# A change to a kernel

A Trainium2 kernel in raw Bass. Each change is traced through the code before it is run; then its result is given, and at the end why.

## The inputs

From the reference program:

~~~python
kernel_name = 'mk_gnn_ffn_d2_gnn_r16_4bb171'
~~~

The reference program's inputs, by name, type and shape:

~~~text
x: float32 [6250, 256]
src: int32 [100000]
dst: int32 [100000]
edge_attr_4: float32 [100000, 4]
edge_weight: float32 [100000]
L0_gnn_W1: float32 [256, 512]
L0_gnn_b1: float32 [512]
L0_gnn_W2: float32 [512, 256]
L0_gnn_b2: float32 [256]
L0_ffn_router_w: float32 [8, 256]
L0_ffn_w1: float32 [8, 256, 256]
L0_ffn_b1: float32 [8, 256]
L0_ffn_w2: float32 [8, 256, 256]
L0_ffn_b2: float32 [8, 256]
L1_gnn_mlp_w: float32 [5, 512, 256]
L1_gnn_mlp_b: float32 [5, 256]
L1_gnn_ew1: float32 [5, 1, 128]
L1_gnn_ew2: float32 [5, 3, 128]
L1_gnn_bn_g: float32 [5, 256]
L1_gnn_bn_b: float32 [5, 256]
L1_ffn_W_gat: float32 [256, 16]
L1_ffn_att_src: float32 [4, 4]
L1_ffn_att_dst: float32 [4, 4]
L1_ffn_b_gat: float32 [16]
L1_ffn_ln_gamma: float32 [16]
L1_ffn_ln_beta: float32 [16]
L1_ffn_W1: float32 [4, 256, 512]
L1_ffn_b1: float32 [4, 512]
L1_ffn_W2: float32 [4, 512, 256]
L1_ffn_b2: float32 [4, 256]
L1_ffn_edge_index: int32 [2, 65536]
~~~

## The kernel

This version passes the check below. Parts that the changes do not touch are left out, as marked.

~~~python
from contextlib import ExitStack
import concourse.bass as bass
from concourse import mybir
F32 = mybir.dt.float32
I32 = mybir.dt.int32
BF16 = mybir.dt.bfloat16
F16 = mybir.dt.float16
F32R = mybir.dt.float32r
ALU = mybir.AluOpType
ACT = mybir.ActivationFunctionType
AX = mybir.AxisListType
ds = bass.ds
P = 128
# ... lines 14 to 25 left out
NG = NT // GT
# ... lines 27 to 29 left out
S = 4
SU = S * U
AHEAD = SU - U
V = 8
LAYERS = 5
HEADS, XD = 4, 4
HX = HEADS * XD
# ... lines 37 to 40 left out
START = 1
TW = D + 4
AW = HEADS + HX
# ... lines 44 to 49 left out
NC2 = chunks_of(E2)
# ... lines 51 to 53 left out
RA, RC, RD = 3, 6, 2
HW_N, HG = 20, 2
# ... lines 56 to 59 left out
LQ = -(-(-(-(E1 - HW_N * E1 // NT) // P) + 1) // SU) * SU
# ... lines 61 to 63 left out
NQ = LQ + HQ
LP = -(-(LQ + NT - 1) // SU) * SU
# ... lines 66 to 85 left out
    def __call__(self, ins, wait=True):
# ... lines 87 to 90 left out
def hold(eng):
    eng.nop(nofuse=True)
# ... lines 93 to 108 left out
class Sort:
    def __init__(self, sp, sh, T, nchunks, key, rec, row, cw, one, cuts=(), keys=NT, win=None):
        parts, self.one, self.keys = P, one, keys
        self.sh, self.parts, self.T, self.nchunks = sh, parts, T, nchunks
# ... lines 113 to 125 left out
        self.after = sp.sb("after", [lanes, nchunks])
        self.sums = sp.ps("sums", [P, 512])
        self.earlier, self.all = self.sums[:, 0:keys], self.sums[:, apart:apart + keys]
# ... lines 129 to 133 left out
        self.link, self.summed, self.turned = sp.sem("link"), sp.sem("summed"), sp.sem("turned")
        self.after_done, self.winsum, self.rows_done = sp.sem("after_done"), sp.sem("winsum"), sp.sem("rows_done")
        self.part_done = sp.sem("part_done")
    def dve(self, nc, dve):
        sh, parts = self.sh, self.parts
# ... lines 139 to 147 left out
        before, keys = link.n, self.keys
        found = [m.bitcast(BF16)[:, 0:self.T] for m in self.mask]
        def counted(w, j):
            dve.wait_ge(self.link, START + before + w - 1)
            nc.vector.tensor_scalar(found[j], self.by16, sh.wincol[0:parts, ds(w, 1)], 0.0, ALU.is_equal, ALU.add,
                                    accum_out=self.count[:, ds(w, 1)]).then_inc(self.link, 1)
# ... lines 154 to 175 left out
    def _tables(self, nc, dve, link):
        sh = self.sh
        dve.wait_ge(self.turned, START + 1)
# ... lines 179 to 187 left out
        sh, parts, n_t, before = self.sh, self.parts, t1 - t0, link.n
# ... lines 189 to 228 left out
        sh, parts = self.sh, self.parts
# ... lines 230 to 233 left out
    def _tables_pe(self, nc, pe):
        sh = self.sh
        pe.wait_ge(self.ends_done, START + 1)
        nc.tensor.matmul(self.endps, self.ends[0:1, 1:NT + 1], sh.ones[0:1, 0:1], start=True,
                         stop=True).then_inc(self.turned, 1)
# ... lines 239 to 243 left out
class PackedSort(Sort):
# ... lines 245 to 264 left out
        self.total, self.before = sp.sb("total", [P, 1]), self.sums[:, self.spare + 8:self.spare + 9]
# ... lines 266 to 272 left out
        sh, row = self.sh, slice(PAIR_ROW, PAIR_ROW + 1)
# ... lines 274 to 310 left out
    def _tables(self, nc, dve, link):
        sh, keys, row = self.sh, self.keys, slice(PAIR_ROW, PAIR_ROW + 1)
        ends = self.ends[:, 1:keys + 1]
        last, cut, begin = (self.marks[:, n, :] for n in range(3))
# ... lines 315 to 333 left out
        dve.wait_ge(self.turned, START + 6)
# ... lines 335 to 377 left out
        nc.tensor.matmul(self.before, self.sh.below, self.total, start=True, stop=True).then_inc(self.ranked, 1)
        super().pe(nc, pe)
    def _tables_pe(self, nc, pe):
        sh = self.sh
        pe.wait_ge(self.marked, START + 1)
        for n, (k0, k1, *_) in enumerate(self.PARTS):
            for m in range(3):
                at = self.spare + n * 3 + m
                nc.tensor.matmul(self.sums[0:k1 - k0, at:at + 1], self.marks[0:1, m, k0:k1], sh.ones[0:1, 0:1],
                                 start=True, stop=True).then_inc(self.turned, 1)
        pe.wait_ge(self.after_done, START + 1)
        for step in range(2):
            if step:
                pe.wait_ge(self.rows_done, START + step)
# ... lines 392 to 448 left out
    def __init__(self, sp, sh, g, edges, cw, agg, agge=None, place=True, by=None):
        self.by = by
        self.sh, self.g, self.edges, self.cw, self.agg, self.agge = sh, g, edges, cw, agg, agge
        self.hot = [sp.sb(f"hot{s}", [P, U, P]) for s in range(S)] if place else None
        self.turns = g.turns
        self.hot_ready = sp.sem("hot_ready")
        self.bank = [sp.ps(f"bank{u}", [P, 512]) for u in range(U)]
# ... lines 456 to 515 left out
class PairAggregate(Aggregate):
# ... lines 517 to 543 left out
    def _matrices(self, nc, dve, l, i, s, edge_terms):
        dve.wait_ge(self.g.used, START + pairs_before(l) + i * SU + s * U)
        hold(dve)
        if edge_terms:
            windows = windows_of(nc, mybir.EngineType.DVE, self.cw, i * SU + s * U, U)
# ... lines 549 to 576 left out
    def act(self, nc, act, l, edge_terms, zero, before_set, after_set):
        for i in range(0, self.turns_in(l)):
            it = pairs_before(l) // SU + i
            land = numbers_of(nc, mybir.EngineType.Activation, self.land, i * S, S, NQ // U)
            for s in range(S):
# ... lines 582 to 586 left out
                for u, slot in enumerate(slots):
                    nc.scalar.copy(near[:, u, :], self.flat[:, ds(slot * TW, TW)]).then_inc(self.copied, 1)
# ... lines 589 to 596 left out
    def sp(self, nc, sp, l, edge_terms):
# ... lines 598 to 605 left out
        def give(i, s, done):
            sp.wait_ge(self.attr_made, done + START)
            hold(sp)
            sp.dma_start(self.raw[:, s * U:(s + 1) * U, :],
                         self.listed[:, ds(i * SU + s * U, U), :]).then_inc(self.raw_here[s], 16)
# ... lines 611 to 626 left out
class Blocks:
# ... lines 628 to 631 left out
        self.sh, self.table = sh, table
        self.windows, self.end = tables[:, PAIR_KEY:PAIR_KEY + HP], tables[:, PAIR_END:PAIR_END + HK]
# ... lines 634 to 639 left out
        self.bank = sp.ps("bank", [P, 2 * self.APART])
# ... lines 641 to 665 left out
    def pe(self, nc, pe):
        for n in range(0, HP, 4):
            for k, w in enumerate(numbers_of(nc, mybir.EngineType.PE, self.windows, n, 4, HK - 1)):
# ... lines 669 to 672 left out
                for b in range(0, GCODES, 512):
                    m = min(512, GCODES - b)
                    ins = nc.tensor.matmul(self.bank[:, ds((w & 1) * self.APART + b, m)], self.src_hot[j],
                                           self.cell_hot[j][:, b:b + m], start=False, stop=True,
                                           skip_group_check=True)
                ins.then_inc(self.paired, 1)
    def act(self, nc, act):
        act.wait_ge(self.zeroed, START + 1)
        act.wait_ge(self.ready, START + 1)
        for w in range(HK):
# ... lines 683 to 691 left out
            nc.scalar.copy(self.kept[w % 2], self.half(w % 2)).then_inc(self.taken, 1)
# ... lines 693 to 703 left out
class Dense:
# ... lines 705 to 707 left out
    QUARTERS, SLOTS, RING = 4, 3, 4
    PER = HW_N // QUARTERS
    LOADS = GROUPS * QUARTERS
    OWN_LAST = (NP // HW - 1) * 5 // 4
    LOAD, SPLIT, BLOCKS, FIRST, LAG = OWN_LAST + 3, OWN_LAST + 8, OWN_LAST + 14, OWN_LAST + 16, 2
    SETS = LP // U - FIRST
    CHUNKS = GROUPS * HW_N
    TABLE, SLOT, CHUNK = HW_N * 2 * D, SPAN * PER * P // 2, SPAN * P
    def __init__(self, sp, sh, rows, table, blocks, banks, at_of):
        tables = rows[PAIR_ROW:PAIR_ROW + 1, :].bitcast(I32)
        self.sh, self.table, self.blocks, self.bank = sh, table, blocks, banks
# ... lines 719 to 731 left out
        self.widened, self.spent = sp.sem("dense_widened"), sp.sem("dense_spent")
# ... lines 733 to 739 left out
    def load_table(self, nc, act, l, k0, n):
        windows = numbers_of(nc, mybir.EngineType.Activation, self.at, k0, n, NT - 1)
        for k, w in enumerate(windows):
            act.dma_start(self.halves[:, k0 + k, 1, :].bitcast(F32),
                          self.table[ds(w * P, P), 0:D]).then_inc(self.fresh_here, 16)
# ... lines 745 to 762 left out
    def widen(self, nc, act, l, i, s):
# ... lines 764 to 766 left out
        for c in self.of_set(k):
# ... lines 768 to 776 left out
            if at >= self.RING:
                act.wait_ge(self.spent, START + at - self.RING + 1)
            nc.scalar.copy(self.chunk[at % self.RING][:, 0:n * P].rearrange("p (w c) -> p w c", w=n),
                           self.slot[load % self.SLOTS][:, 0:n, m * P:(m + 1) * P]).then_inc(self.widened, 1)
    def pe(self, nc, pe, l, i, s):
# ... lines 782 to 784 left out
        for c in self.of_set(k):
# ... lines 786 to 797 left out
            ins.then_inc(self.spent, 1)
    def dve(self, nc, dve, l, i, s, settled):
# ... lines 800 to 813 left out
        for g in groups:
            n, at = self.width(g) * P, g * self.SPAN * P
            dve.wait_ge(self.spent, START + d * self.CHUNKS + (g + 1) * HW_N)
# ... lines 817 to 826 left out
class Grow:
    HB1, HB2, PRES, SLOTS1, SLOTS2, HIDS = 4, 2, 3, 3, 4, 4
    LEAD, COST1, COST2 = 64, 5.0, 1.76
    def __init__(self, sp, sh, spare, room, x0, both, x2, first, router, mixture):
        self.sh, self.tok, self.x0, self.both, self.x2 = sh, sh.agg, x0, both, x2
        self.first, self.router, self.mixture = first, router, mixture
        self.w1, self.w2 = sp.sb("w1", [P, XB, FB, self.HB2 * P]), sp.sb("w2", [P, XB * self.HB2, D])
# ... lines 834 to 866 left out
        self.xn_done, self.turned, self.kept = sp.sem("xn_done"), sp.sem("turned"), sp.sem("kept")
# ... lines 868 to 871 left out
    def sp(self, nc, sp):
        w1, b1, w2, b2 = self.first
        sp.dma_start(self.v1, w1.rearrange("(f p) h -> p f h", p=P)).then_inc(self.first_here, 16)
# ... lines 875 to 883 left out
        w1, b1, w2, b2 = self.mixture
# ... lines 885 to 887 left out
        for e in range(XB):
            sp.dma_start(self.w1[:, e], w1[e].rearrange("(f p) h -> p f h", p=P)).then_inc(self.expert_here[e], 16)
# ... lines 890 to 914 left out
    def pe(self, nc, pe):
        sh = self.sh
# ... lines 917 to 935 left out
        def turn(n):
# ... lines 937 to 942 left out
            ins.then_inc(self.turned, 1)
# ... lines 944 to 1024 left out
    def act(self, nc, act):
# ... lines 1026 to 1037 left out
        def keep(n):
            act.wait_ge(self.turned, START + n + 1)
# ... lines 1040 to 1102 left out
    def _normalise(self, nc, dve, k, x):
# ... lines 1104 to 1106 left out
        dve.wait_ge(self.turned, START + k * GT)
# ... lines 1108 to 1111 left out
    def dve(self, nc, dve):
# ... lines 1113 to 1152 left out
        for g in range(NG):
            acc, before = self.acc2[g % 3], self.acc2[(g - 1) % 3]
# ... lines 1155 to 1178 left out
class LastFfn:
# ... lines 1180 to 1183 left out
        self.acc, self.old = tiles[0:2], [tiles[2 + 2 * n:4 + 2 * n] for n in range(len(parts))]
        self.w1, self.w2 = sp.sb("w1", [P, FB, HB * P]), sp.sb("w2", [P, HB, D])
# ... lines 1186 to 1193 left out
    def sp_load(self, nc, sp):
        w1, b1, w2, b2 = self.d
        sp.dma_start(self.w1, w1.rearrange("(f p) h -> p f h", p=P)).then_inc(self.loaded, 16)
# ... lines 1197 to 1199 left out
    def sp(self, nc, sp):
        rows = self.out.shape[0] - (NG - 1) * GW
        whole, rest = rows // P, rows % P
        def load(g):
# ... lines 1204 to 1206 left out
            sp.dma_start(self.acc[j], group_rows(self.base, g)).then_inc(self.here[j], 16)
# ... lines 1208 to 1211 left out
        for g in range(NG - 1):
            sp.wait_ge(self.y_used, START + (g + 1) * GT)
            sp.dma_start(group_rows(self.out, g), self.acc[g % 2]).then_inc(self.stored[g % 2], 16)
# ... lines 1215 to 1218 left out
        sp.dma_start(self.out[at:at + whole * P, :].rearrange("(t p) d -> p t d", p=P),
                     self.acc[j][:, 0:whole, :]).then_inc(self.stored[j], 16)
        if rest:
            sp.dma_start(self.out[at + whole * P:at + rows, :],
                         self.acc[j][0:rest, whole, :]).then_inc(self.stored[j], 16)
        for k in range(2):
            sp.wait_ge(self.stored[k], (len(range(k, NG, 2)) + (1 if rest and k == j else 0)) * 16)
    def pe(self, nc, pe):
        HB = self.HB
# ... lines 1228 to 1265 left out
    def dve(self, nc, dve):
        terms = len(self.parts) + 1
        dve.wait_ge(self.loaded, 4 * 16)
        for g in range(NG):
            acc = self.acc[g % 2]
# ... lines 1271 to 1287 left out
class Norm:
    def __init__(self, sp, sh, src, normed=None, both=None, tok=None, head=None, head_out=None, add=None,
                 summed=None, depth=2):
        self.sh, self.src, self.normed, self.both, self.tok = sh, src, normed, both, tok
        self.head, self.head_out, self.add, self.summed = head, head_out, add, summed
# ... lines 1293 to 1301 left out
        self.turned, self.xn_done, self.out_done = sp.sem("turned"), sp.sem("xn_done"), sp.sem("out_done")
# ... lines 1303 to 1321 left out
    def sp(self, nc, sp):
# ... lines 1323 to 1344 left out
        def group(g, j, i, last):
            if self.depth == 2 and not last:
                load_next(g, j)
            store(g, j)
            if self.depth == 1 and not last:
                load_next(g, j)
# ... lines 1351 to 1353 left out
    PER = 3
    def dve(self, nc, dve):
        def group(g, j, i, last):
            x = self.x[j % self.depth]
            link = Chain(dve, self.link, g * self.PER)
            dve.wait_ge(self.here[j % self.depth], (i if self.depth == 2 else g) * 16 + 16)
            if self.add is not None:
                for t in range(GT):
                    dve.wait_ge(self.add_turned, START + g * GT + t + 1)
                    nc.vector.tensor_tensor(x[:, t, :], x[:, t, :], self.turn[t % 2][:, 0:D],
                                            ALU.add).then_inc(self.added[t % 2], 1)
                dve.wait_ge(self.added[0], START + (g + 1) * 4)
                dve.wait_ge(self.added[1], START + (g + 1) * 3)
            for t in range(GT):
                ins = nc.vector.bn_stats(self.stats[:, t, :], x[:, t, :])
            link(ins)
            hold(dve)
            for t in range(GT):
                ins = nc.vector.bn_aggr(self.mv[:, t, :], self.stats[:, t, :])
            link(ins)
            nc.vector.tensor_scalar(self.rstd, self.mv[:, :, 1], LN_EPS, None, ALU.add).then_inc(self.var_done, 1)
            dve.wait_ge(self.root_done, START + g + 1)
            link(nc.vector.reciprocal(self.rstd, self.rstd))
            if self.normed is not None or self.both is not None:
                dve.wait_ge(self.stored, START + g * (16 * self.stores))
            if self.tok is not None:
                dve.wait_ge(self.turned, START + g * GT)
            for t in range(GT):
                ins = nc.vector.tensor_scalar(self.xn[:, t, :], x[:, t, :], self.mv[:, t, 0:1],
                                              self.rstd[:, t:t + 1], ALU.subtract, ALU.mult)
                ins.then_inc(self.xn_done, 1)
            dve.wait_ge(self.xn_done, START + (g + 1) * GT)
            if self.both is not None:
                nc.vector.tensor_tensor(self.sum, x, self.xn, ALU.add).then_inc(self.out_done, 1)
            else:
                nc.vector.sem_inc(self.out_done, 1)
            if self.head is not None:
                dve.wait_ge(self.head_done, START + (g + 1) * GT)
                nc.vector.tensor_copy(self.head_out[:, ds(g * GT, GT), :],
                                      self.prod[:, 0:GT * 64].rearrange("p (t m) -> p t m", t=GT)[:, :, 0:self.M]
                                      ).then_inc(self.head_used, 1)
        self.groups(dve, group)
    def pe(self, nc, pe):
        if self.add is None and self.tok is None:
            return
        for g in range(0, NG):
# ... lines 1400 to 1416 left out
            for t in range(GT):
# ... lines 1418 to 1423 left out
                ins.then_inc(self.turned, 1)
# ... lines 1425 to 1428 left out
    def act(self, nc, act):
        for g in range(0, NG):
# ... lines 1431 to 1438 left out
            for t in range(GT if self.tok is not None else 0):
                j = t % 2
                act.wait_ge(self.turned, START + g * GT + t + 1)
                if self.head is not None:
                    act.wait_ge(self.head_done, START + g * GT)
                    nc.scalar.copy(self.slot[:, t, :], self.turn[2 + j][:, 0:D]).then_inc(self.slotted, 1)
                nc.scalar.copy(self.tok[:, :, ds((g * GT + t) * P, P)],
                               self.turn[2 + j][:, 0:D].rearrange("p (f n) -> p f n", f=FB)).then_inc(self.copied[j], 1)
class Degree:
    COLS = 16
    STEPS = -(-E1T // COLS)
    def __init__(self, sp, sh, win, rec, out):
        self.sh, self.win, self.rec, self.place, self.out = sh, win, rec, rec[:, :, 1], out
# ... lines 1452 to 1456 left out
        bank = sp.ps("bank", [P, 512])
# ... lines 1458 to 1461 left out
        self.dinv_done, self.turned = sp.sem("dinv_done"), sp.sem("turned")
# ... lines 1463 to 1465 left out
    def dve_end(self, nc, dve):
        sh = self.sh
        dve.wait_ge(self.counted, START + self.STEPS)
# ... lines 1469 to 1476 left out
        dve.wait_ge(self.turned, START + 1)
# ... lines 1478 to 1485 left out
    def pe_end(self, nc, pe):
        pe.wait_ge(self.dinv_done, START + 1)
        nc.tensor.transpose(self.col, self.dinv, self.sh.ident[0:NT, 0:NT]).then_inc(self.turned, 1)
# ... lines 1489 to 1536 left out
class Layers:
# ... lines 1538 to 1543 left out
        self.sh, self.scat, self.given, self.table = sh, scat, given, table
# ... lines 1545 to 1553 left out
        self.a.hot = [hots[:, s * U * P:(s + 1) * U * P].rearrange("p (u n) -> p u n", u=U) for s in range(S)]
# ... lines 1555 to 1596 left out
        sh = self.sh
# ... lines 1598 to 1655 left out
    def pe(self, nc, pe):
        sh = self.sh
# ... lines 1658 to 1676 left out
        def own(l, m):
            pe.wait_ge(self.own_added, START + self.own_base(l) + m)
            hold(pe)
            for o in range(FB):
                for kk in range(FB):
                    ins = nc.tensor.matmul(self.own[:, o, 0:HW], self.w[:, kk, o * P:(o + 1) * P],
                                           sh.h[:, kk, ds(m * HW, HW)], start=(kk == 0),
                                           stop=(l == 0 and kk == FB - 1))
                if l:
                    ins = nc.tensor.matmul(self.own[:, o, 0:HW], self.ewm[:, o * P:(o + 1) * P],
                                           self.agge[:, ds(m * HW, HW)], start=False, stop=True)
# ... lines 1688 to 1697 left out
        for l in range(LAYERS):
# ... lines 1699 to 1701 left out
            for i in range(self.a.turns_in(l)):
                for s in range(S):
                    self.a.pe_set(nc, pe, l, i, s, l == 0)
                    m = self.own_at(l, i, s)
                    if m is not None:
# ... lines 1707 to 1717 left out
    def dve(self, nc, dve):
        sh = self.sh
# ... lines 1720 to 1742 left out
        def add_own(at, m):
            dve.wait_ge(self.own_done, START + at + m + 1)
            hold(dve)
            here = sh.agg[:, :, ds(m * HW, HW)]
# ... lines 1747 to 1754 left out
        def after_set(l, i, s):
# ... lines 1756 to 1758 left out
            if m is not None:
# ... lines 1760 to 1805 left out
class Shares:
    def __init__(self, sp, v, E, all_first, share, tiles=None):
        self.v, self.E, self.all_first, self.share = v, E, all_first, share
        if tiles is None:
            tiles = [sp.sb(n, [P, NT, E]) for n in ("rank", "cmp", "ex")] + [sp.sb(n, [P, NT]) for n in ("most", "total")]
        self.rank, self.cmp, self.ex, self.most, self.total = tiles
        self.low_done, self.ex_done = sp.sem("gate_low"), sp.sem("gate_ex")
    def dve(self, nc, dve, link):
# ... lines 1814 to 1817 left out
        dve.wait_ge(self.ex_done, START + 1)
# ... lines 1819 to 1828 left out
    def act(self, nc, act):
        act.wait_ge(self.low_done, START + 1)
        nc.scalar.activation(self.ex, self.ex, ACT.Exp).then_inc(self.ex_done, 1)
class Tail:
    EARLY, ALL = 2, 3
    HB = 4
    SETS = NC2 // U
    PER = SETS // NG
# ... lines 1837 to 1852 stand in the diff
        self.keep = room[:, self.HB * GW:(self.HB + FB) * GW].rearrange("p (t d) -> p t d", t=GT)
        self.rows = [sp.sb(f"rows{s}", [P, U, GAW]) for s in range(S)]
        self.att = sp.sb("att", [P, 5, HX])
        self.row = sp.sb("row", [P, NT, GAW])
        self.prod = sp.sb("prod", [P, NT, HX])
        self.node = sp.sb("node", [P, NT, 2 * HEADS])
        self.top, self.low = sp.sb("top", [P, NT, HEADS]), sp.sb("low", [P, NT, HEADS])
        self.sums = sp.sb("sums", [P, NT, AW])
        self.cold = [sp.sb(f"cold{j}", [P, U, P], BF16) for j in range(2)]
        self.off = sp.sb("off", [P, HEADS, P], BF16)
        self.R = U * TRI
        self.spreads = [sp.sb(f"spreads{j}", [self.R, HEADS, P], BF16) for j in range(2)]
# ... lines 1865 to 1872 stand in the diff
        early = room[0:3, self.HB * GW:(self.HB + FB) * GW]
        self.b2q = early.bitcast(BF16)[:, 0:self.ALL * 3 * D].rearrange("p (e q d) -> p e q d", e=self.ALL, q=3)
        self.b2r = flat[0:3, NC2 * AW:NC2 * AW + self.ALL * D].rearrange("p (e d) -> p e d", e=self.ALL)
        self.b2s = sp.sb("b2s", [3, self.ALL, D], BF16)
        self.red = [sp.sb(f"red{h}", [P, U, HEADS]) for h in range(2)]
        self.target = sp.sb("target", [P, V, 2 * HEADS])
        self.z, self.z2 = sp.sb("z", [P, V, HEADS]), sp.sb("z2", [P, V, HEADS])
        self.pay, self.pay_rest = [sp.sb(f"pay{h}", [P, V, AW]) for h in range(2)], sp.sb("pay_rest", [P, V, AW])
        self.pay3 = [sp.sb(f"pay3_{h}", [P, 3, V, AW], BF16) for h in range(2)]
        self.node3 = sp.sb("node3", [P, NT, 3, 2 * HEADS], BF16)
        self.acc = sp.ps("acc", [P, 1024])
        self.bank = [sp.ps("bank", [P, 512]), self.acc[:, 0:512]]
# ... lines 1885 to 1888 left out
        self.pt, self.pn = self.tr.bitcast(BF16), halves(self.bank[0])
        self.whole = self.acc[:, self.FROM:self.FROM + NT * AW].rearrange("p (t c) -> p t c", c=AW)
        self.loaded, self.stored = sp.sem("loaded", dma=True), sp.sem("stored", dma=True)
        self.here = [sp.sem(f"here{s}", pool_dma=True) for s in range(S)]
        names = ("link", "rows_ready", "kept", "cold_ready", "maxed", "hot2", "turn_done", "turn_kept",
                 "nodes_done", "z_done", "ex_done", "split", "pay_done", "paid", "cleared")
        (self.link, self.rows_ready, self.kept, self.cold_ready, self.maxed, self.hot2, self.turn_done,
         self.turn_kept, self.nodes_done, self.z_done, self.ex_done, self.split, self.pay_done, self.paid,
# ... lines 1897 to 1906 left out
    def pieces(self, j):
        total = self.EARLY * self.UNIT
        return [divmod(n, self.UNIT) for n in range(j * total // self.PER, (j + 1) * total // self.PER)]
    def unit(self, g, e):
        return g * self.EARLY + e if e < self.EARLY else NG * self.EARLY + g
    def sp(self, nc, sp):
# ... lines 1913 to 1917 left out
        for g in range(0, NG):
            for e in range(self.EARLY):
# ... lines 1920 to 1922 left out
        for g in range(0, NG):
            sp.wait_ge(self.y_kept, START + (self.unit(g, self.EARLY) + 1) * GT)
            hold(sp)
            sp.dma_start(group_rows(self.ys[self.EARLY], g), self.keep).then_inc(self.y_stored, 16)
        sp.wait_ge(self.y_stored, START + NG * self.ALL * 16)
    def pool(self, nc, pool):
        nc.gpsimd.memset(self.sel_f, 1.0).then_inc(self.consts, 1)
        nc.gpsimd.iota(self.of_head_i, [[-1, HEADS]], base=0, channel_multiplier=1).then_inc(self.made, 1)
# ... lines 1931 to 1938 left out
        nodes = lambda c: self.edges.bitcast(I32)[:, c, 0:1]
        for i in range(0, self.SETS // S):
# ... lines 1941 to 1950 left out
    def landed(self, eng, g, j):
        eng.wait_ge(self.here[j % S], (g * (self.PER // S) + j // S + 1) * (16 * U))
    def act(self, nc, act):
        sh = self.sh
        def arrived(g, j):
            k = g * self.PER + j
            act.wait_ge(self.tr_done, START + k + 1)
            act.wait_ge(self.spread, START + (k - 1) * U if not isinstance(k, int) or k else START)
# ... lines 1959 to 1962 left out
        def lift(g, j):
            k, s = g * self.PER + j, j % S
            self.landed(act, g, j)
            hold(act)
            nc.scalar.copy(self.thirds[j % 2], self.rows[s][:, :, AW:GAW].bitcast(BF16)).then_inc(self.lifted, 1)
            nc.scalar.copy(self.all[:, ds(k * U, U), :], self.rows[s][:, :, 0:AW]).then_inc(self.kept, 1)
        def experts(g, pieces):
            for e, n in pieces:
                at = self.unit(g, e)
                if n < self.UP:
                    b, m = divmod(n, 2)
                    if n == 0:
                        act.wait_ge(self.y_done, START + at * GT)
                    act.wait_ge(self.pre_done, START + at * self.UP + n + 1)
                    nc.scalar.activation(self.hid[:, b, m * HW:(m + 1) * HW], self.pre[n % 2][:, 0:HW], ACT.Gelu,
                                         bias=self.b1[:, e * self.HB + b:e * self.HB + b + 1]).then_inc(self.gelu_done, 1)
                else:
                    t = n - self.UP
                    if t == 0:
                        act.wait_ge(self.y_stored, START + at * 16)
                    act.wait_ge(self.y_done, START + at * GT + t + 1)
                    nc.scalar.copy(self.keep[:, t, :], self.y[t % 2][:, 0:D]).then_inc(self.y_kept, 1)
# ... lines 1985 to 1988 left out
        def turn(g, last):
            for j in range(self.PER):
                if not (last and j + 1 == self.PER):
                    arrived(g, j + 1)
                experts(g, self.pieces(j))
                if not last or j + 2 < self.PER:
                    lift(g, j + 2)
        for g in range(0, NG - 1):
            turn(g, False)
# ... lines 1998 to 2019 stand in the diff
    def pe(self, nc, pe):
        sh = self.sh
        def turn_rows(g, j):
            k = g * self.PER + j
            pe.wait_ge(self.lifted, START + k + 1)
            if not isinstance(k, int) or k:
                pe.wait_ge(self.spread_ready, START + k)
            nc.tensor.matmul(self.tr[0:self.R, 0:P], self.thirds[j % 2].rearrange("p u w -> p (u w)"), self.ident,
                             start=True, stop=True).then_inc(self.tr_done, 1)
        def chunk(g, j, u):
            k = g * self.PER + j
# ... lines 2031 to 2039 left out
        def up(g, e, n):
# ... lines 2041 to 2045 left out
            for f in range(FB):
                ins = nc.tensor.matmul(self.pre[n % 2][:, 0:HW], self.w1[e][:, f, b * P:(b + 1) * P],
                                       sh.h[:, f, ds(g * GW + m * HW, HW)], start=(f == 0), stop=(f == FB - 1))
# ... lines 2049 to 2065 left out
        def turn(g, last):
            for j in range(self.PER):
# ... lines 2068 to 2072 left out
                if not (last and j + 1 == self.PER):
                    turn_rows(g, j + 1)
                chunk(g, j, 2)
                chunk(g, j, 3)
                for e, n in some[1:]:
                    piece(g, e, n)
        pe.wait_ge(self.consts, START + 3)
        turn_rows(0, 0)
# ... lines 2081 to 2093 stand in the diff
            for u, w in enumerate(windows):
                ins = nc.tensor.matmul(self.pn[h][:, u * 6 * HEADS:(u + 1) * 6 * HEADS], self.turned[h][:, u, :],
                                       self.node3[:, ds(w, 1), :, :].rearrange("p o q c -> p (o q c)"),
# ... lines 2097 to 2131 stand in the diff
        to = self.top[:, ds(w, 1), :]
        nc.vector.tensor_tensor(to, to, red, ALU.max).then_inc(self.maxed, 1)
    def dve(self, nc, dve):
        sh = self.sh
        link = Chain(dve, self.link)
        dve.wait_ge(self.loaded, 5 * 16)
        across = lambda n: self.att[:, n:n + 1, :].to_broadcast([P, NT, HX])
# ... lines 2139 to 2146 left out
        link(nc.vector.tensor_copy(self.row[:, :, HEADS:AW], self.h16))
        source, rest = self.row[:, :, 0:HEADS], self.low
        thirds = self.row[:, :, AW:GAW].bitcast(BF16)
# ... lines 2150 to 2154 left out
        link(nc.vector.tensor_copy(self.ident, sh.ident))
        link(nc.vector.tensor_copy(self.ones3, sh.ones[0:3, :]))
        for a in range(HEADS):
            link(nc.vector.tensor_scalar(self.off[:, a, :], sh.ident, -BIG, None, ALU.mult))
# ... lines 2159 to 2162 left out
        link(nc.vector.tensor_scalar(self.b2s, self.b2q[:, :, 0, :], sh.ident[0:3, 0:1], None, ALU.mult))
        for q in range(1, 3):
            link(nc.vector.scalar_tensor_tensor(self.b2s, self.b2q[:, :, q, :], sh.ident[0:3, q:q + 1], self.b2s,
# ... lines 2166 to 2169 left out
        def matrices(g, j):
            k = g * self.PER + j
            if not isinstance(k, int) or k > 1:
                dve.wait_ge(self.spread, START + (k - 1) * U)
                hold(dve)
            for u in range(U):
                ins = nc.vector.tensor_scalar(self.cold[j % 2][:, u, :], sh.iota, self.edges[:, ds(k * U + u, 1), 1],
                                              None, ALU.not_equal)
            ins.then_inc(self.cold_ready, 1)
        def largest(g, j, last):
            k = g * self.PER + j
            if not last:
                matrices(g, j + 1)
            red = self.red[j % 2]
            windows = windows_of(nc, mybir.EngineType.DVE, self.cw, k * U, U)
            for u, w in enumerate(windows):
# ... lines 2186 to 2188 left out
                if u:
                    self._max(nc, dve, k * U + u - 1, windows[u - 1], red[:, u - 1:u, :])
            self._max(nc, dve, k * U + U - 1, windows[U - 1], red[:, U - 1:U, :])
        matrices(0, 0)
        for g in range(0, NG - 1):
            for j in range(self.PER):
                largest(g, j, False)
        for j in range(self.PER):
            largest(NG - 1, j, j + 1 == self.PER)
        dve.wait_ge(self.maxed, START + NC2)
        nc.vector.memset(self.acc, 0.0).then_inc(self.cleared, 1)
# ... lines 2200 to 2208 left out
        link(nc.vector.scalar_tensor_tensor(self.low, self.top, 0.2, self.top, ALU.mult, ALU.max))
        nc.vector.tensor_tensor(self.low, self.low, self.node[:, :, HEADS:2 * HEADS],
                                ALU.subtract).then_inc(self.self_low, 1)
        dve.wait_ge(self.self_ex, START + 1)
        nc.vector.tensor_copy(self.sums[:, :, 0:HEADS], self.low)
        wide = self.low.rearrange("p t (a o) -> p t a o", o=1).to_broadcast([P, NT, HEADS, XD])
        link(nc.vector.tensor_tensor(by_head(self.sums[:, :, HEADS:AW]), by_head(self.h16), wide, ALU.mult))
# ... lines 2216 to 2227 stand in the diff
            pay, rest, pay3 = self.pay[h], self.pay_rest, self.pay3[h]
            dve.wait_ge(self.split, START + k * 4 + (part + 1))
            if part == 0:
                nc.vector.tensor_copy(pay3[:, 0], pay).then_inc(self.split, 1)
            elif part == 1:
                nc.vector.tensor_tensor(rest, pay, pay3[:, 0], ALU.subtract).then_inc(self.split, 1)
            elif part == 2:
# ... lines 2235 to 2241 stand in the diff
            dve.wait_ge(self.ex_done, START + k)
            hold(dve)
            nc.vector.tensor_reduce(self.target, parts, AX.X, ALU.add).then_inc(self.z_done, 1)
            dve.wait_ge(self.z_done, START + k * 4 + 1)
            nc.vector.tensor_tensor(self.z, rows[:, :, 0:HEADS], self.target[:, :, 0:HEADS],
                                    ALU.add).then_inc(self.z_done, 1)
            dve.wait_ge(self.z_done, START + k * 4 + 2)
            nc.vector.scalar_tensor_tensor(self.z2, self.z, 0.2, self.z, ALU.mult, ALU.max).then_inc(self.z_done, 1)
# ... lines 2250 to 2273 stand in the diff
        link(nc.vector.reciprocal(self.low, den))
        wide = self.low.rearrange("p t (a o) -> p t a o", o=1).to_broadcast([P, NT, HEADS, XD])
        link(nc.vector.tensor_tensor(by_head(self.prod), by_head(out), wide, ALU.mult))
        link(nc.vector.tensor_tensor(self.prod, self.prod, across(2), ALU.add))
        mean = self.top[:, :, 0]
        over = self.top[:, :, 0:1].to_broadcast([P, NT, HX])
# ... lines 2280 to 2293 left out
class AddTurned:
    def __init__(self, sp, sh, table):
        self.sh, self.table = sh, table
# ... lines 2297 to 2299 left out
        self.turned, self.added = sp.sem("turned"), sp.sem("added")
    def sp(self, nc, sp):
        def load(t, j, n):
            sp.wait_ge(self.turned, START + t - 1) if n is None else sp.wait_ge(self.turned, START)
            hold(sp)
            sp.dma_start(self.x[j], self.table[ds(t * P, P), :]).then_inc(self.here[j], 16)
# ... lines 2306 to 2311 left out
    def pe(self, nc, pe, i, j):
# ... lines 2313 to 2316 left out
        for f in range(FB):
            ins = nc.tensor.transpose(self.turn[:, f * P:(f + 1) * P], self.x[j][:, f * P:(f + 1) * P],
                                      self.sh.ident)
        ins.then_inc(self.turned, 1)
    def dve(self, nc, dve, t):
        dve.wait_ge(self.turned, START + t + 1)
        hold(dve)
        to = self.sh.agg[:, :, ds(t * P, P)]
        nc.vector.tensor_tensor(to, to, self.turn.rearrange("p (f n) -> p f n", f=FB), ALU.add).then_inc(self.added, 1)
class Spread:
    FROM = LQ // P
    def __init__(self, sp, sh, take, numbers, srcs, pair_q, pair_w, place, source, cell):
        self.sh, self.numbers, self.pair_q, self.pair_w, self.place = sh, numbers, pair_q, pair_w, place
        self.srcs, self.blocks = srcs[:, self.FROM * P:NQ], (source, cell)
        n = NQ - self.FROM * P
        self.lane = take(P, 1)
        self.turned = [take(P, P) for j in range(2)]
# ... lines 2334 to 2337 left out
        self.got, self.fits, self.group = take(P, HP), take(P, HP), take(P, HP)
# ... lines 2339 to 2345 left out
        for n in range(len(self.parts)):
            self.made_by.append(self.made_by[-1] + (3 if n >= self.FROM else 2))
    def pe(self, nc, pe):
        def flip(n):
            k, m = self.parts[n]
            ins = nc.tensor.transpose(self.turn[0:m, n % 2, :], self.numbers[:, k:k + m], self.sh.ident)
            if n >= self.FROM:
                k = k - self.FROM * P
                ins = nc.tensor.transpose(self.turn[0:m, 2 + n % 2, :], self.code[:, k:k + m], self.sh.ident)
            ins.then_inc(self.flipped, 1)
        flip(0)
        for n, (k, m) in enumerate(self.parts):
            pe.wait_ge(self.made, START + self.made_by[n + 1])
            if n + 1 < len(self.parts):
                if n + 1 == self.FROM:
                    pe.wait_ge(self.coded, START + 1)
                flip(n + 1)
            last = n == len(self.parts) - 1
            for b in range(0, NPR, 512):
                c = min(512, NPR - b)
                ins = nc.tensor.matmul(self.sums[:, b:b + c], self.turned[n % 2][0:m, :],
                                       self.picks[n % 2][0:m, b:b + c], start=(n == 0), stop=last)
            if n >= self.FROM:
                ins = nc.tensor.matmul(self.code_sums[:, 0:HP], self.code_turned[n % 2][0:m, :],
                                       self.picks[n % 2][0:m, LP:NPR], start=(n == self.FROM), stop=last)
            ins.then_inc(self.taken, 1)
    def _codes(self, nc, link):
        sh, code, i, j = self.sh, self.code, self.code_i, self.code_j
# ... lines 2374 to 2383 left out
    def dve(self, nc, dve):
# ... lines 2385 to 2387 left out
        for n, (k, m) in enumerate(self.parts):
# ... lines 2389 to 2393 left out
            nc.vector.tensor_copy(self.turned[n % 2][0:m, :], self.turn[0:m, n % 2, :]).then_inc(self.made, 1)
            if n >= self.FROM:
# ... lines 2396 to 2400 left out
        group = self.group
        link(nc.vector.tensor_scalar(group, place, -GROUP_FAR / 2, None, ALU.is_lt))
        link(nc.vector.scalar_tensor_tensor(place, group, GROUP_FAR, place, ALU.mult, ALU.add))
# ... lines 2404 to 2409 left out
        link(nc.vector.scalar_tensor_tensor(cell, group, -float(GCODES), cell, ALU.mult, ALU.add))
# ... lines 2411 to 2414 left out
def program(nc, x, src, dst, edge_attr_4, edge_weight, L0_gnn_W1, L0_gnn_b1, L0_gnn_W2, L0_gnn_b2, L0_ffn_router_w,
# ... lines 2416 to 2420 left out
    listA, listC, listD = (table(n, [P * c, r]) for n, c, r in
                           (("listA", NC1, RA), ("listC", NQ, RC), ("listD", NC2, RD)))
# ... lines 2423 to 2427 left out
    with ExitStack() as whole:
        sb = lambda name, shape, dt=F32: whole.enter_context(nc.sbuf_tensor(name, shape, dt))[:]
        sh = Shared()
        rows = sb("rows", [P, NP])
        cwD = rows[64:65, 0:NC2].bitcast(I32)
        sh.agge = rows[0:4, :]
        sh.h = sb("h", [P, FB, NP])
        agg_at = nc.sbuf_base
        sh.agg = sb("agg", [P, FB, NP])
        sh.inside_h = lambda name, word, words: nc.alloc_sbuf_tensor_at(name, [P, words], F32R,
                                                                        offset=agg_at + 4 * word)[:]
        sh.ident, sh.iota, sh.ones = (sb(n, [P, P]) for n in ("ident", "iota", "ones"))
        sh.wincol = sb("wincol", [P, KEYS])
        sh.src_count, sh.first = rows[:, NP - NT:NP], sb("first", [P, 1])
        sh.scale, sh.shift, sh.dinv_col = sb("scale", [P, FB]), sb("shift", [P, FB]), sb("dinv_col", [P, NT])
# ... lines 2443 to 2463 left out
        sh.chunkrow, sh.below = take(P, max(NC1, NPR)), take(P, P)
# ... lines 2465 to 2478 left out
        def setup(space):
# ... lines 2480 to 2483 left out
            pads = [sp_.sb(f"pad{n}", [P, c, r]) for n, c, r in ((0, NC1, RA), (1, NQ, RC), (2, NC2, RD))]
# ... lines 2485 to 2497 left out
            with nc.Block() as block:
# ... lines 2499 to 2521 left out
                def _(pool):
# ... lines 2523 to 2534 left out
                    nc.gpsimd.memset(sh.ident, 0.0).then_inc(const, 1)
# ... lines 2536 to 2559 left out
                def _(act):
# ... lines 2561 to 2563 left out
                    nc.scalar.copy(recA[:, :, 2], wt_sb).then_inc(recs, 1)
                    nc.scalar.copy(recC.bitcast(I32)[:, :, 0], src_sb)
                    nc.scalar.copy(recC[:, :, 2:6], attr_sb)
                    nc.scalar.copy(recD.bitcast(I32)[:, :, 0], from_sb).then_inc(recs, 1)
# ... lines 2568 to 2582 left out
                bank, numbers_made = numbers.ps("bank", [P, 512]), numbers.sem("made")
# ... lines 2584 to 2608 left out
        def first_sums(space):
            sp_ = space("sums")
            edges = sp_.sb("edges", [P, NC1, RA])
# ... lines 2612 to 2616 left out
            with nc.Block() as block:
                @block.sync
                def _(sp):
                    sp.dma_start(edges.rearrange("p c w -> p (c w)"), lanes(listA)).then_inc(here, 16)
# ... lines 2621 to 2713 left out
        def messages(space):
            sp_ = space("msg")
            edges = sp_.sb("edges", [P, NQ], I32)
# ... lines 2717 to 2790 left out
        def last_mixture(space):
            sp_ = space("gat")
            share = sp_.sb("share", [P, NT, XD])
            with ExitStack() as part:
                space2 = lambda n: Space(nc, part, sp_.sems, "gat_" + n)
                q = space2("in")
                h16, edges = q.sb("h16", [P, NT, HX]), q.sb("edges", [P, NC2, RD])
                w1 = [q.sb(f"w1_{e}", [P, FB, Tail.HB * P]) for e in range(Tail.ALL)]
# ... lines 2799 to 2801 left out
                with ExitStack() as part1:
# ... lines 2803 to 2805 left out
                    with nc.Block() as block:
                        @block.sync
                        def _(sp):
# ... lines 2809 to 2812 left out
                            for e in range(Tail.ALL):
                                sp.dma_start(w1[e], L1_ffn_W1[e].rearrange("(f p) h -> p f h", p=P)).then_inc(here, 16)
# ... lines 2815 to 2884 left out
~~~

## The check

Each version is built for the chip and then run in the instruction-level simulator with its race detector on. The run must end, and the outputs must be finite and agree with the reference within bounds. A version can fail by a data race, a semaphore race, a deadlock, NaN or inf, wrong values, a read of memory that it has not written, or a refusal by the build. The simulator fills memory that was never written with NaN and refuses most reads of bytes that still belong to an earlier tile.

## Change 1, to the kernel above

~~~diff
--- before.py
+++ after.py
@@ -1837,16 +1837,17 @@
     UP, DOWN = 2 * HB, GT
     UNIT = UP + DOWN
     STEPS = NC2 // (V * NG)
+    ALL_STEPS = NC2 // V
+    HOTS = 4
     FROM = 512 % AW
     NEAR = [0, 2, 4, 6, None, 9, 10, 12, 13, 14]
     FAR = [1, 3, 5, 7, 8, None, 11, None, None, None]
     assert STEPS * V * NG == NC2 and STEPS == len(NEAR) == len(FAR)
-    assert PER * NG == SETS and PER % S == 0
+    assert PER * NG == SETS and PER % S == 0 and HOTS == 2 * EARLY
     def __init__(self, sp, sh, h16, table, edges, cw, share, d, weights, ys, room):
         self.sh, self.h16, self.table, self.edges, self.cw, self.d = sh, h16, table, edges, cw, d
         self.share, self.ys = share, ys
         self.w1, self.w2, self.b1, self.b2 = weights
-        self.pairs = NC2 // (2 * V)
         flat = sh.agg.rearrange("p f n -> p (f n)")
         self.all = flat[:, 0:NC2 * AW].rearrange("p (c w) -> p c w", w=AW)
         self.hid = room[:, 0:self.HB * GW].rearrange("p (b n) -> p b n", b=self.HB)
@@ -1865,8 +1866,9 @@
         self.sel = sp.sb("sel", [self.R, U, P], BF16)
         self.sel_f = self.prod.rearrange("p t h -> p (t h)")[0:self.R, 0:U * P].rearrange("p (u n) -> p u n", u=U)
         self.of_head, self.of_head_i = sp.sb("of_head", [self.R, HEADS]), sp.sb("of_head_i", [self.R, HEADS], I32)
-        spent = self.w1[self.EARLY - 1].rearrange("p f h -> p (f h)").bitcast(BF16)
-        self.hot = [spent[:, h * V * P:(h + 1) * V * P].rearrange("p (u n) -> p u n", u=V) for h in range(2)]
+        spent = [self.w1[e].rearrange("p f h -> p (f h)").bitcast(BF16) for e in range(self.HOTS // 2)]
+        self.hot = [spent[h // 2][:, h % 2 * V * P:(h % 2 + 1) * V * P].rearrange("p (u n) -> p u n", u=V)
+                    for h in range(self.HOTS)]
         self.turned = [sp.sb(f"turned{h}", [P, V, P], BF16) for h in range(2)]
         self.ident = sp.sb("ident", [P, P], BF16)
         self.ones3 = sp.sb("ones3", [3, P], BF16)
@@ -1998,22 +2000,24 @@
         turn(NG - 1, True)
         act.wait_ge(self.self_low, START + 1)
         nc.scalar.activation(self.low, self.low, ACT.Exp).then_inc(self.self_ex, 1)
-        def keep_turned(k, h):
+        def keep_turned(k):
             act.wait_ge(self.turn_done, START + k + 1)
-            nc.scalar.copy(self.turned[h].rearrange("p u n -> p (u n)"), self.pt).then_inc(self.turn_kept, 1)
-        def group(g, last):
+            nc.scalar.copy(self.turned[k % 2].rearrange("p u n -> p (u n)"), self.pt).then_inc(self.turn_kept, 1)
+        def group(g):
             for j in range(self.STEPS):
-                k, h = g * self.STEPS + j, j % 2
+                k = g * self.STEPS + j
                 act.wait_ge(self.z_done, START + k * 4 + 4)
-                nc.scalar.activation(self.pay[h][:, :, 0:HEADS], self.z, ACT.Exp).then_inc(self.ex_done, 1)
-                if not (last and j + 1 == self.STEPS):
-                    keep_turned(k + 1, 1 - h)
-                came = ([self.FAR[j - 1]] if j else []) + [self.NEAR[j]]
-                experts(g, [(self.EARLY, n) for n in came if n is not None])
-        keep_turned(0, 0)
-        for g in range(0, NG - 1):
-            group(g, False)
-        group(NG - 1, True)
+                nc.scalar.activation(self.pay[k % 2][:, :, 0:HEADS], self.z, ACT.Exp).then_inc(self.ex_done, 1)
+                if j and self.FAR[j - 1] is not None:
+                    experts(g, [(self.EARLY, self.FAR[j - 1])])
+                if k + 2 < self.ALL_STEPS:
+                    keep_turned(k + 2)
+                if self.NEAR[j] is not None:
+                    experts(g, [(self.EARLY, self.NEAR[j])])
+        for k in range(2):
+            keep_turned(k)
+        for g in range(0, NG):
+            group(g)
         act.wait_ge(self.var_done, START + 1)
         nc.scalar.activation(self.top[:, :, 0], self.top[:, :, 0], ACT.Sqrt).then_inc(self.root_done, 1)
         self.gate.act(nc, act)
@@ -2081,13 +2085,16 @@
         for g in range(0, NG - 1):
             turn(g, False)
         turn(NG - 1, True)
-        def turn_hots(k, h):
+        def turn_hots(k):
             pe.wait_ge(self.hot2, START + k + 1)
             pe.wait_ge(self.turn_kept, START + k)
             for u in range(V):
-                ins = nc.tensor.transpose(self.pt[:, u * P:(u + 1) * P], self.hot[h][:, u, :], self.ident)
+                ins = nc.tensor.transpose(self.pt[:, u * P:(u + 1) * P], self.hot[k % self.HOTS][:, u, :], self.ident)
             ins.then_inc(self.turn_done, 1)
-        def look_up(k, h):
+        def look_up(k):
+            h = k % 2
+            if k:
+                pe.wait_ge(self.z_done, START + (k - 1) * 4 + 1)
             windows = windows_of(nc, mybir.EngineType.PE, self.cw, k * V, V)
             pe.wait_ge(self.turn_kept, START + k + 1)
             hold(pe)
@@ -2097,35 +2104,34 @@
                                        start=True, stop=True)
             ins.then_inc(self.nodes_done, 1)
             return windows
-        def pay(k, h, windows):
+        def pay(k, windows):
             pe.wait_ge(self.pay_done, START + k + 1)
             for u, w in enumerate(windows):
                 for q in range(3):
-                    ins = nc.tensor.matmul(self.acc[:, ds(w * AW + self.FROM, AW)], self.hot[h][:, u, :],
-                                           self.pay3[h][:, q, u, :], start=False, stop=True, skip_group_check=True)
+                    ins = nc.tensor.matmul(self.acc[:, ds(w * AW + self.FROM, AW)], self.hot[k % self.HOTS][:, u, :],
+                                           self.pay3[k % 2][:, q, u, :], start=False, stop=True, skip_group_check=True)
             ins.then_inc(self.paid, 1)
-        def group(g, last, windows):
+        def group(g, windows):
             for j in range(self.STEPS):
-                k, h = g * self.STEPS + j, j % 2
-                more = not (last and j + 1 == self.STEPS)
-                if more:
-                    turn_hots(k + 1, 1 - h)
+                k = g * self.STEPS + j
+                after = look_up(k + 1) if k + 1 < self.ALL_STEPS else None
+                if k + 2 < self.ALL_STEPS:
+                    turn_hots(k + 2)
                 if self.NEAR[j] is not None:
                     piece(g, self.EARLY, self.NEAR[j])
-                after = look_up(k + 1, 1 - h) if more else None
-                pay(k, h, windows)
+                pay(k, windows)
                 windows = after
                 if self.FAR[j] is not None:
                     piece(g, self.EARLY, self.FAR[j])
             return windows
         pe.wait_ge(self.reduced, START + NC2 + 1)
         pe.wait_ge(self.gelu_done, START + NG * self.EARLY * self.UP)
-        turn_hots(0, 0)
-        windows = look_up(0, 0)
+        turn_hots(0)
+        turn_hots(1)
+        windows = look_up(0)
         pe.wait_ge(self.cleared, START + 1)
-        for g in range(0, NG - 1):
-            windows = group(g, False, windows)
-        group(NG - 1, True, windows)
+        for g in range(0, NG):
+            windows = group(g, windows)
     def _max(self, nc, dve, c, w, red):
         dve.wait_ge(self.reduced, START + c + 2)
         dve.wait_ge(self.maxed, START + c)
@@ -2216,12 +2222,12 @@
         dve.wait_ge(self.kept, START + self.SETS)
         dve.wait_ge(self.gelu_done, START + NG * self.EARLY * self.UP)
         hold(dve)
-        def edge_matrices(k, h):
-            if not isinstance(k, int) or k:
-                dve.wait_ge(self.paid, START + k - 1)
+        def edge_matrices(k):
+            if k >= self.HOTS:
+                dve.wait_ge(self.paid, START + k - self.HOTS + 1)
                 hold(dve)
             for u in range(V):
-                ins = nc.vector.tensor_scalar(self.hot[h][:, u, :], sh.iota, self.edges[:, ds(k * V + u, 1), 1], None,
+                ins = nc.vector.tensor_scalar(self.hot[k % self.HOTS][:, u, :], sh.iota, self.edges[:, ds(k * V + u, 1), 1], None,
                                               ALU.is_equal)
             ins.then_inc(self.hot2, 1)
         def cut(k, h, part):
@@ -2235,7 +2241,8 @@
                 nc.vector.tensor_copy(pay3[:, 1], rest).then_inc(self.split, 1)
             else:
                 nc.vector.tensor_tensor(pay3[:, 2], rest, pay3[:, 1], ALU.subtract).then_inc(self.pay_done, 1)
-        def step(k, h, last):
+        def step(k):
+            h = k % 2
             rows = self.all[:, ds(k * V, V), :]
             parts = self.pn[h][:, 0:V * 6 * HEADS].rearrange("p (u q c) -> p u c q", u=V, q=3)
             dve.wait_ge(self.nodes_done, START + k + 1)
@@ -2250,24 +2257,23 @@
             dve.wait_ge(self.z_done, START + k * 4 + 3)
             nc.vector.tensor_tensor(self.z, self.z2, self.target[:, :, HEADS:2 * HEADS],
                                     ALU.subtract).then_inc(self.z_done, 1)
-            if not last:
-                edge_matrices(k + 1, 1 - h)
+            if k + 2 < self.ALL_STEPS:
+                edge_matrices(k + 2)
             dve.wait_ge(self.ex_done, START + k + 1)
+            if k >= 2:
+                dve.wait_ge(self.paid, START + k - 1)
+            hold(dve)
             pay = self.pay[h][:, :, HEADS:AW].rearrange("p u (a x) -> p u a x", a=HEADS)
             ex = self.pay[h][:, :, 0:HEADS].rearrange("p u (a o) -> p u a o", o=1).to_broadcast([P, V, HEADS, XD])
             nc.vector.tensor_tensor(pay, rows[:, :, HEADS:AW].rearrange("p u (a x) -> p u a x", a=HEADS), ex,
                                     ALU.mult).then_inc(self.split, 1)
             for part in range(4):
                 cut(k, h, part)
-        edge_matrices(0, 0)
-        for h in range(2):
-            step(h, h, False)
-        for i in range(1, self.pairs - 1):
-            for h in range(2):
-                step(i * 2 + h, h, False)
-        for h in range(2):
-            step(self.pairs * 2 - 2 + h, h, h == 1)
-        dve.wait_ge(self.paid, START + NC2 // V)
+        for k in range(2):
+            edge_matrices(k)
+        for k in range(self.ALL_STEPS):
+            step(k)
+        dve.wait_ge(self.paid, START + self.ALL_STEPS)
         link(nc.vector.tensor_tensor(self.sums, self.sums, self.whole, ALU.add))
         den, out = self.sums[:, :, 0:HEADS], self.sums[:, :, HEADS:AW]
         link(nc.vector.tensor_scalar(den, den, 1e-16, None, ALU.add))
~~~

### Trace

1. The diff, hunk by hunk.
- Constants: `ALL_STEPS = NC2 // V` and `HOTS = 4` are added, the assert gains `HOTS == 2 * EARLY`, and `self.pairs` goes.
- `self.hot`: two bf16 tiles in `w1[1]` become four, two in `w1[0]` and two in `w1[1]`.
- `act`: `keep_turned` runs two steps ahead. FAR pieces now come before it and NEAR pieces after. Semaphores are `turn_done`, `turn_kept`, `z_done` and `ex_done`.
- `pe`: `turn_hots(k + 2)` now follows `look_up(k + 1)`, which gains a wait on `z_done`. `pay` uses `hot[k % 4]` and `pay3[k % 2]`. PSUM areas are `pt`, `pn` and `acc`.
- `dve`: `edge_matrices` waits on `paid` from k = 4, `step` builds matrices k + 2, and a `paid` wait is added before the payload. The final wait is rewritten.

2. Constants. `NC2 == STEPS * V * NG`, so ALL_STEPS = 10·NG, which equals the trips of `group`. EARLY is 2, so the assert holds. The old last call `self.pairs * 2 - 1` is the same last k. No printed line still uses `self.pairs`.

3. Do four hots fit? The old tiles used bf16 elements 0..2047 of `w1[1]` (V·P = 1024 each). `w1` is built by one list comprehension with one shape, so `w1[0]` is the same size. h = 0, 1 go to `w1[0]` at 0 and 1024, and h = 2, 3 to `w1[1]`. No overlap and no new allocation.

4. Is `w1[0]` still read when DVE first writes `hot[0]`? Its readers are the `up` matmuls with e = 0. DVE executes `dve.wait_ge(self.gelu_done, START + NG * self.EARLY * self.UP)` and `hold(dve)` first. That count covers every Gelu of both early experts in all groups, and each Gelu waits on `pre_done` from its matmuls. The third expert uses `w1[2]`. Closed.

5. First trips on PE. `turn_hots(0)` needs `hot2` START+1. `turn_hots(1)` needs `hot2` START+2 and `turn_kept` START+1. DVE issues `edge_matrices(0)` and `(1)` before any step, and ACT issues `keep_turned(0)` and `(1)` before any Exp. `pt` is thus rewritten only after ACT has read it. `look_up(0)` needs `turn_kept` START+1 and fills `pn[0]`.
In group trip k=0, `look_up(1)` waits for `z_done` START+1 (the reduce of step 0) and `turn_kept` START+2. `turn_hots(2)` waits for `hot2` START+3, which DVE gives in step 0 after its fourth `z_done`, with no wait in between. `pay(0)` needs `pay_done` START+1. DVE needs only `ex_done` START+1 for it, and ACT gives that as soon as `z_done` is START+4. Everything advances.

6. Does `look_up(k+1)` collide with DVE in PSUM? `self.pn = halves(self.bank[0])`, so both halves sit in one bank. The Trainium skill's PSUM page makes an access by two engines to one bank and quadrant an error even at disjoint columns. Step k's reader of `parts` is the `tensor_reduce`, first of its four `z_done` increments. The new wait with argument k+1 is `START + k * 4 + 1`, exactly that reduce complete. Step k+1 reads only after `nodes_done`, put on the last matmul. The removed ordering (the old keep of k+1 following the Exp of k) is replaced by this wait.

7. Reuse of `turned`. `keep_turned(k + 2)` overwrites `turned[k % 2]`, read by `look_up(k)`. ACT has already waited for `z_done` START+4k+4, which follows `nodes_done` START+k+1. For k=2, slot 0 gets matrices 4 after look_up(2) is complete. Closed.
`pt`: `turn_hots(k+2)` waits for `turn_kept` START+k+2, so copy k+1 has left the bank. ACT's copy k+2 waits for `turn_done` START+k+3.

8. Reuse of `hot`. In step k, `edge_matrices(k+2)` writes slot (k+2)%4, last held by k-2. The wait is `START + (k+2) - 4 + 1` = START+k-1, which means pays 0..k-2 complete. At k=2: matrices 4, slot 0, `paid` START+1, pay(0) done. The transposes of k-2 came earlier on PE, and the TensorE page says matmuls complete in program order. For k=0, 1 the slots 2 and 3 are fresh.
Could PE block this? In trip k it waits in `turn_hots(k+2)` for `hot2`, but pay(k-2) was issued two trips before. No cycle.

9. Reuse of `pay3`. The old protection was the stronger `paid` wait in the old `edge_matrices`. Does its weakening expose `pay3[h]`? Step k writes it after `if k >= 2: dve.wait_ge(self.paid, START + k - 1)` and `hold(dve)`, hence after pay(k-2). At k=3 the wait is START+2, pay(1) done, slot 1. Closed.

10. Reuse of `pay_rest`, a single buffer. Step k-1's part 3 reads it and step k's part 1 writes it. The old `paid` wait implied `pay_done` of k-1, and the new one does not. Is the pair ordered otherwise? Both are on DVE, whose queue the skill calls strict FIFO. Between them DVE waits for `z_done` START+4k+1, the completion of a reduce queued after part 3. The kernel already takes a later instruction's increment as covering earlier ones in `ins.then_inc(self.hot2, 1)`, placed on the last of eight writes. ACT's `ex_done` for k also depends on that chain. No overlap follows.

11. `pay[h]`, `z`, `target`. ACT's Exp of k writes `pay[k%2]` after `z_done` START+4k+4. DVE's readers of k-2 are the payload multiply and parts 0 and 1, whose `split` increments were waited on before part 3. `z` is rewritten in step k+1 after DVE's `ex_done` START+k+1 wait. Payload elements HEADS:AW are written by DVE in the same order as before.

12. Expert pieces. ACT order is FAR[j-1], keep(k+2), NEAR[j], and PE order is NEAR[j], pay(k), FAR[j]. Piece numbers run 0, 1, …, 14 on both, and FAR[9] is None, so nothing is lost between groups.
Trip j=4: ACT does Exp(4), Gelu 7 (FAR[3]) and keep(6). PE does look_up(5), turn_hots(6), pay(4) and piece 8. The first down piece needs Gelu 7, which ACT can reach because Exp(4) needs only step 4's z, whose lookup PE made in the previous trip.
ACT copies piece 8 after Exp(5). PE piece 10 needs that y slot at j=6, and ACT's trip 5 precedes it. Piece 13 at j=8 needs 11, copied by ACT in its trip 7 after Exp. The wait lines inside `up` and `down` are left out, but two-buffer dependencies close on these trips.

13. ACT before keep: FAR[j-1] needs PE's piece after pay(k-1), which needs `pay_done` START+k, and that needs Exp(k-1), already issued. PE in trip k waits for `turn_kept` START+k+2, given by ACT's trip k-1. No circle.

14. Last trips. At k=ALL-2, look_up(ALL-1) runs and neither turn, keep nor edge matrices are issued on any engine. At k=ALL-1, `after` is None while `windows` still holds the last set for `pay`. All three engines use the same `k + 2 < self.ALL_STEPS`. DVE ends on `paid` START+ALL_STEPS, every pay complete, before reading `self.whole`.

15. Registers and semaphores. Two sets of eight windows were already alive through the old `pay`, and now they live also through a piece whose g is a Python number. `z_done` gains a waiter, and in the steps DVE alone still increments it. `pay` touches `acc` only after `cleared`, unchanged.

16. Weighing. No fault was met. The riskiest new access is `look_up(k+1)` into the bank that DVE reads for step k, closed by `pe.wait_ge(self.z_done, START + (k - 1) * 4 + 1)`. Next is `pay3`, closed by the added `paid` wait. What remains open is the contents of left-out lines, such as another user of `w1[0]`. The forecast is that the version passes.

Verdict before the run: it passes the check (chance of passing: 90 in 100).

### Result

The version passed the check. It also gave the right result on a Trainium2 chip.

## Why change 1 passed

A near version failed with a data race:

~~~text
PsumBankConflict: PSUM bank conflict (core 0): PE WRITE(gat_att_bank) and the earlier DVE READ(gat_att_bank) both use PSUM bank 2, partitions 0-31, and nothing orders them: the earlier instruction is DVE instruction #15142 and engine PE is only synchronized with DVE instructions through #15141.
Prior Instruction I-229507 : DVE TensorReduce out=[dt.float32@gat_att_target_set:[[64, 128], [1, 64]]] in=[dt.float32@gat_att_bank_set:[[512, 128], [24, 8], [1, 8], [8, 3]]] op=AluOpType.add axis=AxisListType.X  update:S[gat_att_z_done]++1
[cut]
~~~

From that version to this one:

~~~diff
--- before.py
+++ after.py
@@ -2094,4 +2094,6 @@
         def look_up(k):
             h = k % 2
+            if k:
+                pe.wait_ge(self.z_done, START + (k - 1) * 4 + 1)
             windows = windows_of(nc, mybir.EngineType.PE, self.cw, k * V, V)
             pe.wait_ge(self.turn_kept, START + k + 1)
~~~

Both halves of `self.pn` come from `halves(self.bank[0])`, so switching h does not change the bank. `look_up(k + 1)` can be issued while DVE is still in step k, whose `tensor_reduce` reads that bank. A PE write beside that read breaks the bank rule. The Trainium skill's PSUM page states it: two engines may not access one bank and quadrant at once, even at disjoint columns.

With argument k + 1, `pe.wait_ge(self.z_done, START + (k - 1) * 4 + 1)` waits for `START + k * 4 + 1`. The reduce is the first of step k's four `z_done` increments, so the wait ends exactly when it completes.

The near version differs only by lacking the `if k:` and this wait. Its message names the pair: a PE write to `gat_att_bank` against DVE #15142, a `TensorReduce` that updates `gat_att_z_done`, with PE synchronized only through #15141. Which step that is, the message does not say.

Before the change, `keep_turned(k + 1)` followed the Exp of k, which waited for all four `z_done` increments of step k. The `turn_kept` wait in `look_up` therefore covered the read. With `keep_turned(k + 2)` issued two steps ahead, matrix k + 1 is kept before that Exp, and the cover is gone.

The trace in hindsight. Step 6 decided it: it placed both halves in one bank, counted the wait to the reduce's increment, and named the removed order through the old keep. The near version's message confirms that pair.

Recounted: the waits in steps 8 and 9 (`paid` START+1 at k=2, START+2 at k=3) and the piece orders in step 12 agree with the code.

Step 12 left the waits inside `up` and the down pieces open, and step 16 left open another user of `w1[0]`. The simulator pass settles both for the checker. The chip gave the right result in its run. Step 10's `pay_rest` order rests on DVE's queue order and the `z_done` chain, and the simulator accepted it.

To carry over. When copies are moved further ahead in a pipeline between engines, check which PSUM reads the old copy wait covered by way of another engine. Treat two halves of one bank as one place, and count the replacing wait to the reader's own increment.
